# A change to a kernel

A Trainium2 kernel in raw Bass. Each change is traced through the code before it is run; then its result is given, and at the end why.

## The inputs

From the reference program:

~~~python
kernel_name = 'mk_decoder_preln_d1_seqx_r4_f136d1'
~~~

The reference program's inputs, by name, type and shape:

~~~text
x: float32 [4, 512, 256]
ctx_1024: float32 [4, 512, 256]
L0_attn_W_in: float32 [768, 256]
L0_attn_conv_w: float32 [384, 1, 4]
L0_attn_conv_b: float32 [384]
L0_attn_W_g: float32 [768, 384]
L0_attn_b_g: float32 [768]
L0_attn_forget_base: float32 [384]
L0_attn_W_out: float32 [256, 384]
L0_xattn_wq: float32 [256, 256]
L0_xattn_bq: float32 [256]
L0_xattn_wk: float32 [256, 256]
L0_xattn_bk: float32 [256]
L0_xattn_wv: float32 [256, 256]
L0_xattn_bv: float32 [256]
L0_xattn_wo: float32 [256, 256]
L0_xattn_bo: float32 [256]
L0_xattn_pos_bias: float32 [512, 512]
L0_xattn_gamma: float32 [256]
L0_xattn_beta: float32 [256]
L0_xattn_w1: float32 [256, 1024]
L0_xattn_b1: float32 [1024]
L0_xattn_w2: float32 [1024, 256]
L0_xattn_b2: float32 [256]
L0_ffn_wqkv: float32 [2, 256, 1536]
L0_ffn_q_scale: float32 [2, 64]
L0_ffn_k_scale: float32 [2, 64]
L0_ffn_wo: float32 [2, 512, 256]
L0_ffn_ln_g: float32 [2, 256]
L0_ffn_ln_b: float32 [2, 256]
L0_ffn_w1: float32 [2, 256, 1364]
L0_ffn_b1: float32 [2, 1364]
L0_ffn_w2: float32 [2, 682, 256]
L0_ffn_b2: float32 [2, 256]
~~~

## The kernel

This version passes the check below. Parts that the changes do not touch are left out, as marked.

~~~python
from contextlib import ExitStack
# ... lines 2 to 7 stand in the diff
P = 128
NB, T, D = 4, 512, 256
TT = T // P
NT = NB * TT
KD = D // P
# ... lines 13 to 17 left out
LAYERS, HEADS, DH = 2, 8, 64
INNER = HEADS * DH
KI = INNER // P
# ... lines 21 to 26 stand in the diff
BETA_EPS = 1e-6
NEG = -1e30
# ... lines 29 to 31 left out
L_G, L_B, L_B1A, L_B1G = 0, 2, 4, 10
NLCOL = 16
# ... lines 34 to 40 stand in the diff
        def signals(names):
            return [ctx.enter_context(nc.semaphore(n)) for n in names.split()]
        bank = [ctx.enter_context(nc.psum_tensor(f"bank{i}", [P, 512], F32)) for i in range(8)]
        stream = sb("stream", [P, NT, D])
        cols = sb("cols", [P, NCOL])
# ... lines 46 to 52 stand in the diff
        rstd = sb("rstd", [P, TT])
        normed = sb("normed", [P, TT, D])
        normed_t = sb("normed_t", [P, KD, T])
# ... lines 56 to 66 stand in the diff
        w_o = sb("w_o", [P, KD, D], stack=st12)
        w_1 = sb("w_1", [P, KD, FH], stack=st12)
        w_2 = sb("w_2", [P, KF, D], stack=st12)
        emb = sb("emb", [P, NT, D], stack=st12)
        ew = sb("ew", [P, TT, T], stack=st12)
        ew_t = sb("ew_t", [P, TT, T], stack=st12)
        ew_stat = sb("ew_stat", [P, TT, 2], stack=st12)
# ... lines 74 to 100 left out
        a_t = sb("a_t", [P, KD, T], stack=st2)
        a_b2 = sb("a_b2", [P, TT, D], stack=st2)
        ff = sb("ff", [P, KF, T], stack=st2)
        mixed_out = sb("mixed_out", [P, TT, D], stack=st2)
        lstats = sb("lstats", [P, 2, TT, 6], stack=st2)
        lmv = sb("lmv", [P, 2, TT, 2], stack=st2)
        lveps = sb("lveps", [P, 2, TT], stack=st2)
# ... lines 108 to 127 stand in the diff
        row_max = sb("row_max", [P, 2, HEADS])
        row_bias = sb("row_bias", [P, 2, HEADS])
        row_sum = sb("row_sum", [P, 2, HEADS])
        row_rsum = sb("row_rsum", [P, HEADS])
# ... lines 132 to 139 stand in the diff
        (n_stats, n_aggr, n_eps, n_rstd, n_norm) = signals("n_stats n_aggr n_eps n_rstd n_norm")
        (a_tp, a_tp_out, a_full, a_thf, a_th, a_gelu, a_exp, a_sq, a_beta, a_raw, a_tap0, a_tap, a_conv,
         a_xs0, a_xs, a_scan, a_gh, a_o, a_res) = signals(
            "a_tp a_tp_out a_full a_thf a_th a_gelu a_exp a_sq a_beta a_raw a_tap0 a_tap a_conv "
            "a_xs0 a_xs a_scan a_gh a_o a_res")
        (e_band, e_max, e_neg, e_exp, e_tp, e_tp_out) = signals("e_band e_max e_neg e_exp e_tp e_tp_out")
        (b_emb, b_embo, b_tp, b_tp_out, b_full, b_kmax, b_kbias, b_ek, b_ekv, b_eq, b_tk, b_tk_out, b_aft, b_den,
         b_rec, b_y, b_o, b_mix, b_ta, b_ta_out, b_relu, b_f1, b_ab2, b_f2, b_sum, b_res) = signals(
            "b_emb b_embo b_tp b_tp_out b_full b_kmax b_kbias b_ek b_ekv b_eq b_tk b_tk_out b_aft b_den b_rec "
            "b_y b_o b_mix b_ta b_ta_out b_relu b_f1 b_ab2 b_f2 b_sum b_res")
        (l_stats, l_aggr, l_eps, l_rstd, l_mid, l_out) = signals("l_stats l_aggr l_eps l_rstd l_mid l_out")
        (n_inner, b_x2, out_sum) = signals("n_inner b_x2 out_sum")
        (c_zero, c_tab, c_lcols, c_xs, c_xt, c_xt_out, c_p, c_sq, c_v, c_ss, c_clip, c_rn, c_rq, c_rope, c_add,
         c_kn, c_t, c_kt, c_qe, c_qo, c_qk, c_tt, c_nb, c_ex, c_pt, c_pt_out, c_pv, c_ri, c_on, c_ot, c_ot_out,
         c_wo, c_res) = signals(
            "c_zero c_tab c_lcols c_xs c_xt c_xt_out c_p c_sq c_v c_ss c_clip c_rn c_rq c_rope c_add c_kn c_t "
# ... lines 156 to 163 stand in the diff
        ov = out.rearrange("b (t p) d -> p (b t) d", p=P)
        cv = ctx_in.rearrange("b (t p) d -> p (b t) d", p=P)
        def wait_alone(engine, sem, value):
            engine.wait_ge(sem, value)
            if not isinstance(value, int):
                engine.nop(nofuse=True)
        @block.sync
        def _(sp):
            sp.dma_start(stream[:, 0:TT, :], xv[:, 0:TT, :]).then_inc(x0_in, 16)
            sp.dma_start(cols[:, :], cols_in).then_inc(col_in, 16)
            sp.dma_start(w_in_sb[:, :, :], w_in).then_inc(w1s_in, 16)
            sp.dma_start(w_gate_sb[:, :, :], w_gate).then_inc(wg_in, 16)
            sp.dma_start(stream[:, TT:NT, :], xv[:, TT:NT, :]).then_inc(xr_in, 16)
            sp.dma_start(w_out_sb[:, :, :], w_out).then_inc(wor_in, 16)
            sp.dma_start(ew[:, :, :], pos_bias).then_inc(pos_in, 16)
            sp.dma_start(emb[:, :, :], cv).then_inc(ctx_sem, 16)
            for n, (w, src) in enumerate(((w_k, wk), (w_v, wv), (w_q, wq), (w_o, wo_x))):
                sp.dma_start(w[:, :, :], src).then_inc(aft_in, 16)
            sp.dma_start(rows[:, :, :], rows_in).then_inc(rows_sem, 16)
            sp.dma_start(w_1[:, :, :], w1_x).then_inc(mlp_in, 16)
            sp.dma_start(w_2[:, :, :], w2_x).then_inc(mlp_in, 16)
            sp.dma_start(rope_sb[:, :, :, :], rope).then_inc(rope_in, 16)
# ... lines 186 to 196 stand in the diff
                sp.wait_ge(d_norm, 8 * m)
# ... lines 198 to 216 stand in the diff
            sp.wait_ge(out_sem, 16 * NB)
        @block.gpsimd
        def _(pool):
# ... lines 220 to 258 left out
            def add_b2(b):
                pool.wait_ge(l_out, 8 * b + 4)
                pool.wait_ge(l_mid, 8 * b)
                pool.tensor_tensor(a_b2[:, :, :], a_tok[:, :, :],
                                   rows[:, R_B2:R_B2 + 1, :].to_broadcast([P, TT, D]), ALU.add).then_inc(b_ab2, 1)
# ... lines 264 to 274 left out
            def finish(b, nxt, norm2):
# ... lines 276 to 282 left out
                if nxt:
# ... lines 284 to 286 left out
                finish(b, True, True)
# ... lines 288 to 300 stand in the diff
                pool.tensor_copy(x_tile[:, par, :], inner[:, tile, :]).then_inc(c_xs, 1)
            def rotate(n, par):
                for i, dst in enumerate((q_tok, k_tok)):
                    pool.wait_ge(c_rope, 6 * n + 3 * i + 3)
                    pool.wait_ge(c_t, 2 * n - 2) if not (isinstance(n, int) and n == 0) else None
                    pool.tensor_tensor(dst[:, par, :], rot[:, 2 * i, :], rot[:, 2 * i + 1, :], ALU.add)\
                        .then_inc(c_add, 1)
            def rnorm(n, w):
                pool.wait_ge(c_ss, n + 1)
                wait_alone(pool, c_kn, n)
                pool.tensor_scalar(norms[:, 1, :], norms[:, 0, :], 1e-24, 1.0, ALU.max, ALU.mult).then_inc(c_clip, 1)
# ... lines 312 to 316 left out
            def attention(n0, b, l, nxt):
                for w in range(TT):
                    if w == 0 or nxt:
                        v = (w + 3) % TT
                        copy_tile(n0 + w + 3, (b + (w + 3) // TT) * TT + v, (w + 3) % 2, l * NB + b + (w + 3) // TT + 1)
# ... lines 322 to 327 stand in the diff
                    .then_inc(d_eps, 1)
                pool.wait_ge(d_eps, m + 1)
                pool.tensor_tensor(rstd[:, :], var_eps[:, :], minus_half[:, 0:TT], ALU.pow).then_inc(d_rstd, 1)
            with pool.Fori(0, LAYERS) as l:
                n0 = l * NT
                pool.wait_ge(c_xt, n0)
                for w in range(3):
                    wait_alone(pool, b_res, l * NB + 1)
# ... lines 336 to 351 left out
            for b in range(NB):
                pool.wait_ge(b_res, NB * LAYERS + b + 1)
# ... lines 354 to 356 left out
        def _(dve):
            def norm(n, b, to_inner=False):
# ... lines 359 to 364 left out
                for t in range(TT):
                    dst = inner[:, b * TT + t, :] if to_inner else normed[:, t, :]
                    done = n_norm if not to_inner else n_inner if t < TT - 1 else b_res
                    dve.tensor_scalar(dst, stream[:, b * TT + t, :], mean_var[:, t, 0:1],
                                      rstd[:, t:t + 1], ALU.subtract, ALU.mult).then_inc(done, 1)
# ... lines 370 to 382 left out
            def recurrence(b):
                for j in range(KR):
                    dve.wait_ge(a_th, 3 * b + j + 1)
                    dve.scalar_tensor_tensor(th_in[:, j, :], th_in[:, j, :], 1.0, conv[:, j, :], ALU.add,
                                             ALU.mult).then_inc(a_xs0, 1)
                dve.wait_ge(a_beta, b + 1)
                for j in range(KR):
                    dve.wait_ge(a_xs0, 3 * b + j + 1)
                    dve.tensor_tensor(th_in[:, j, :], th_in[:, j, :], beta[:, j, :], ALU.mult).then_inc(a_xs, 1)
                for j in range(KR):
                    dve.wait_ge(a_xs, 3 * b + j + 1)
                    dve.tensor_tensor_scan(scanned[:, j, :], alpha[:, j, :], th_in[:, j, :], 0.0, ALU.mult,
                                           ALU.add).then_inc(a_scan, 1)
# ... lines 396 to 407 left out
            def embed(b, n):
# ... lines 409 to 416 left out
                dve.tensor_tensor(normed[:, :, :], normed[:, :, :], emb[:, tiles(b), :], ALU.add).then_inc(b_emb, 1)
            def keys_values(b):
# ... lines 419 to 426 left out
                for m in range(KD):
                    dve.wait_ge(b_kmax, 4 * b + 2 + m + 1)
                    dve.tensor_scalar(kstat[:, m, 2:3], kstat[:, m, 1:2], cols[:, C_BK + m:C_BK + m + 1], None,
                                      ALU.add).then_inc(b_kbias, 1)
                for m in range(KD):
                    dve.wait_ge(b_full, 6 * b + 2 + m + 1)
                    dve.wait_ge(b_ek, 2 * b + m + 1)
                    dve.scalar_tensor_tensor(ekv[:, m, :], bank[4 + m][:, :], cols[:, C_BV + m:C_BV + m + 1],
                                             ek[:, m, :], ALU.add, ALU.mult).then_inc(b_ekv, 1)
            def gated_ratio(b):
                for m in range(KD):
# ... lines 438 to 445 left out
                    dve.tensor_tensor(y[:, m, :], y[:, m, :], num[:, :], ALU.mult).then_inc(b_y, 1)
            def lstat(i, s, src, done, of):
                for t in range(TT):
                    dve.wait_ge(done, of + t // 2 + 1)
                    dve.bn_stats(lstats[:, s, t, :], src[:, t, :]).then_inc(l_stats, 1)
# ... lines 451 to 453 left out
            def norm_affine(i, s, src, dst):
                for t in range(TT):
                    dve.wait_ge(l_aggr, 4 * i + t + 1)
                    dve.scalar_tensor_tensor(src[:, t, :], src[:, t, :], lmv[:, s, t, 0:1], rows[:, R_GAMMA, :],
                                             ALU.subtract, ALU.mult).then_inc(l_mid, 1)
                dve.wait_ge(l_rstd, i + 1)
                for t in range(TT):
                    dve.wait_ge(l_mid, 4 * i + t + 1)
                    dve.scalar_tensor_tensor(dst[:, t, :], src[:, t, :], lrstd[:, s, t:t + 1], rows[:, R_BETA, :],
                                             ALU.mult, ALU.add).then_inc(l_out, 1)
# ... lines 464 to 488 left out
            dve.tensor_scalar(half_bf[:, :], cols[:, C_BG:C_BG + 2 * KR], 0.5, None, ALU.mult).then_inc(fb_vec, 1)
            dve.wait_ge(fb_step, 3)
            dve.wait_ge(fb_vec, 1)
            dve.tensor_tensor(fb_tmp[:, 2, :], fb_tmp[:, 2, :], fb_tmp[:, 0, :], ALU.add).then_inc(fb_vec, 1)
            dve.wait_ge(fb_vec, 3)
            dve.tensor_scalar(m4sp[:, :], fb_tmp[:, 2, :], -4.0, None, ALU.mult).then_inc(fb_vec, 1)
# ... lines 495 to 505 left out
            dve.tensor_scalar(ew_stat[:, :, 1], ew_stat[:, :, 0], -1.0, None, ALU.mult).then_inc(e_neg, 1)
# ... lines 507 to 536 left out
            def tables(l):
                for i in range(4):
                    s = qk_scale_sb[:, l, i // 2, :].unsqueeze(1)
                    src = rope_sb[:, i, :, :]
                    dst = rope_l[:, i, :, :]
                    if i % 2:
                        for lo, other in ((0, DH // 2), (DH // 2, 0)):
                            dve.tensor_tensor(dst[:, :, lo:lo + DH // 2], src[:, :, lo:lo + DH // 2],
                                              s[:, :, other:other + DH // 2].to_broadcast([P, TT, DH // 2]),
                                              ALU.mult).then_inc(c_tab, 1)
                    else:
                        dve.tensor_tensor(dst, src, s.to_broadcast([P, TT, DH]), ALU.mult).then_inc(c_tab, 1)
            def rope_products(n, w, i, first=False):
                src = bank[i][:, :].rearrange("p (h d) -> p h d", d=DH)
# ... lines 551 to 557 left out
                for lo, other in ((0, DH // 2), (DH // 2, 0)):
                    sin = rope_l[:, 2 * i + 1, w:w + 1, lo:lo + DH // 2].to_broadcast([P, HEADS, DH // 2])
                    dve.tensor_tensor(rotated[:, :, lo:lo + DH // 2], src[:, :, other:other + DH // 2], sin,
                                      ALU.mult).then_inc(c_rope, 1)
            def sum_squares(n):
                dve.wait_ge(c_sq, 2 * n + 2)
                dve.wait_ge(c_clip, n)
                dve.tensor_reduce(norms[:, 0, :], squares[:, :, :].rearrange("p i (h d) -> p (i h) d", d=DH), AX_X,
                                  ALU.add).then_inc(c_ss, 1)
            def norm_keys(n, par):
# ... lines 568 to 570 left out
                dve.tensor_tensor(k, k, norms[:, 2, HEADS:2 * HEADS].unsqueeze(2).to_broadcast([P, HEADS, DH]),
                                  ALU.mult).then_inc(c_kn, 1)
# ... lines 573 to 576 left out
            def masked(n, w, i, first=False):
# ... lines 578 to 588 left out
                dve.scalar_tensor_tensor(row_bias[:, w % 2, 2 * i:2 * i + 2], row_max[:, w % 2, 2 * i:2 * i + 2],
                                         -1.0, q_rnorm[:, w, 2 * i:2 * i + 2], ALU.mult, ALU.mult).then_inc(c_nb, 1)
# ... lines 591 to 602 left out
            def att_residual(n, tile):
                dve.wait_ge(c_wo, n + 1)
                dve.tensor_tensor(inner[:, tile, :], inner[:, tile, :], bank[2][:, 0:D], ALU.add).then_inc(c_res, 1)
            def attention(n0, b, l, nxt):
                for w in range(TT):
# ... lines 608 to 619 left out
                        rope_products(n + 2, (w + 2) % TT, 1)
# ... lines 621 to 626 stand in the diff
                        q_odd(n + 1)
                    normalise(n, w)
# ... lines 629 to 634 stand in the diff
                    dve.bn_stats(stats[:, t, 6 * i:6 * i + 6], src).then_inc(d_stats, 1)
# ... lines 636 to 639 left out
            def mlp_norm(m, b):
                dve.wait_ge(d_rstd, m + 1)
                dve.wait_ge(d_tp, 2 * m)
                for t in range(TT):
# ... lines 644 to 670 stand in the diff
                tables(l)
# ... lines 672 to 677 stand in the diff
                        rope_products(n0 + w, w, i, first=(w == 0))
# ... lines 679 to 684 stand in the diff
                attention(n0 + (NB - 1) * TT, NB - 1, l, False)
                for t in range(TT):
# ... lines 687 to 692 stand in the diff
                mlp(l * NB + NB - 1, NB - 1, False)
        @block.scalar
        def _(act):
            def transposed_out(b):
                for c in range(KD):
                    act.wait_ge(a_tp, 2 * b + c + 1)
                    act.activation(normed_t[:, c, :], bank[c][:, :], ACT.Copy).then_inc(a_tp_out, 1)
            def inputs(b):
                for j in range(KR):
                    u = 12 * b + j
                    src = bank[2 + j % 4]
                    act.wait_ge(a_full, u + 1)
                    act.activation(raw[:, j, TAPS - 1:TAPS - 1 + T], src[:, :], ACT.Copy).then_inc(a_raw, 1)
# ... lines 706 to 709 left out
                for j in range(KR):
                    act.wait_ge(a_full, 12 * b + KR + j + 1)
                    act.activation(gate_act[:, b % 2, j, :], bank[2 + (KR + j) % 4][:, :], ACT.Gelu).then_inc(a_gelu, 1)
# ... lines 713 to 750 left out
            for j in range(TT):
                act.wait_ge(e_tp, j + 1)
                act.activation(ew_t[:, j, :], bank[2 + j][:, :], ACT.Copy).then_inc(e_tp_out, 1)
            def transposed_emb(b):
                for c in range(KD):
                    act.wait_ge(b_tp, 2 * b + c + 1)
                    act.activation(normed_t[:, c, :], bank[c][:, :], ACT.Copy).then_inc(b_tp_out, 1)
# ... lines 758 to 772 left out
            def mlp(b):
                for c in range(KD):
                    act.wait_ge(b_ta, 2 * b + c + 1)
                    act.activation(a_t[:, c, :], bank[c][:, :], ACT.Copy).then_inc(b_ta_out, 1)
# ... lines 777 to 783 left out
            def mixing(b, nxt):
# ... lines 785 to 788 left out
                if nxt:
                    by_token(b + 1)
            with act.Fori(0, NB - 1) as b:
                mixing(b, True)
# ... lines 793 to 800 stand in the diff
                act.wait_ge(c_ss, n)
                act.activation(squares[:, i, :], bank[i][:, :], ACT.Square).then_inc(c_sq, 1)
            def values(n, w):
                act.wait_ge(c_p, 3 * n + 3)
                act.activation(v_tok[:, w, :], bank[0][:, :], ACT.Copy).then_inc(c_v, 1)
            def keys(n, w):
                act.wait_ge(c_t, 2 * n + 1)
                act.activation(k_t[:, :, w * P:(w + 1) * P], bank[2][:, :].rearrange("p (c t) -> p c t", t=P),
                               ACT.Copy).then_inc(c_kt, 1)
            def q_even(n):
                act.wait_ge(c_t, 2 * n + 2)
                act.activation(q_heads[0:64, :, :].rearrange("p (c e) t -> p e c t", e=2)[:, 0, :, :],
                               bank[2][0:64, :].rearrange("p (c t) -> p c t", t=P), ACT.Copy).then_inc(c_qe, 1)
# ... lines 814 to 824 left out
            def probs_transposed(n, w, i):
# ... lines 826 to 829 left out
                if w:
                    act.activation(probs_t[:, i % 2, :, :], bank[4 + i % 2][:, :].rearrange("p (c t) -> p c t", t=P),
                                   ACT.Copy).then_inc(c_pt_out, 1)
                else:
                    act.activation(probs_t[:, i % 2, 0:4:2, :],
                                   bank[4 + i % 2][:, :].rearrange("p (c t) -> p c t", t=P)[:, 0:4:2, :],
                                   ACT.Copy).then_inc(c_pt_out, 1)
# ... lines 837 to 862 left out
            def mlp_input(m):
                for c in range(KD):
# ... lines 865 to 885 stand in the diff
                    values(n0 + w, w)
                x_transposed(n0 + 2, 2)
# ... lines 888 to 895 left out
                    mlp(l * NB + b, True)
# ... lines 897 to 902 stand in the diff
                    for t in range(TT):
# ... lines 904 to 989 left out
            def keys_by_token(b):
                for i in range(4):
                    src, h = (ek, ekv)[i // 2], i % 2
# ... lines 993 to 1076 left out
            def transpose_x(n, par, free):
                for sem, v in free:
                    pe.wait_ge(sem, v)
                pe.wait_ge(c_xs, n + 1)
                for c in range(KD):
                    ins = pe.transpose(bank[2][:, c * P:(c + 1) * P], x_tile[:, par, c * P:(c + 1) * P], ident[:, :])
# ... lines 1083 to 1098 stand in the diff
                pe.wait_ge(c_kn, n + 1)
                for c in range(KI):
                    ins = pe.transpose(bank[2][:, c * P:(c + 1) * P], k_tok[:, par, c * P:(c + 1) * P], ident[:, :])
                ins.then_inc(c_t, 1)
# ... lines 1103 to 1144 left out
            def transpose_o(n, free):
                for sem, v in free:
# ... lines 1147 to 1151 left out
            def project_o(n):
# ... lines 1153 to 1155 left out
                ins.then_inc(c_wo, 1)
            def attention(n0, nxt):
                free = [(c_qe, n0 + 1), (c_qo, n0 + 1), (c_res, n0)]
                for w in range(TT):
# ... lines 1160 to 1173 left out
                    if w:
                        project_o(n - 1)
                        free = [(c_res, n)]
# ... lines 1177 to 1179 left out
                    if two and w < TT - 1:
# ... lines 1181 to 1187 stand in the diff
                    transpose_probs(n, w, 3)
                    if one:
                        transpose_q(n + 1, (w + 1) % 2)
                        free = [(c_qe, n + 2), (c_qo, n + 2)]
                    weigh_values(n, w, 3)
                    if w == TT - 1:
                        if two:
                            qkv(n + 2, (w + 2) % TT, 2)
                        transpose_o(n, free)
                        project_o(n)
            def transpose_mlp(m):
                pe.wait_ge(d_norm, 8 * m + 8)
                for c in range(KD):
                    for t in range(TT):
# ... lines 1202 to 1218 stand in the diff
                for k in range(KH):
# ... lines 1220 to 1228 stand in the diff
                mlp_down(m, 0)
                mlp_down(m, 1)
                if nxt:
# ... lines 1232 to 1253 stand in the diff
                mlp(l * NB + NB - 1, False)
def _chunks(w):
    k, n = w.shape
    return w.reshape(k // P, P, n).transpose(1, 0, 2)
def _columns(v):
    return v.reshape(-1, P).T
def kernel(**inputs):
# ... lines 1261 to 1270 left out
    rows = np.broadcast_to(np.stack([a["L0_xattn_bo"], a["L0_xattn_gamma"], a["L0_xattn_beta"],
# ... lines 1272 to 1276 left out
    lcols = np.stack([np.concatenate([
# ... lines 1278 to 1280 left out
    qk_scale = np.broadcast_to(np.stack([a["L0_ffn_q_scale"], a["L0_ffn_k_scale"]], axis=1), (P, LAYERS, 2, DH))
# ... lines 1282 to 1289 left out
    scale = np.concatenate([scale, scale], axis=-1)
    sign = np.concatenate([-np.ones(DH // 2, f32), np.ones(DH // 2, f32)])
    cos, sin = np.cos(freqs), np.sin(freqs) * sign
    rope = np.stack([cos * scale, sin * scale, cos / scale, sin / scale]).astype(f32)
    rope = rope.reshape(4, TT, P, DH).transpose(2, 0, 1, 3)
    w2 = np.zeros((LAYERS, KH * P, D), f32)
# ... lines 1296 to 1301 stand in the diff
        "w_out": _chunks(a["L0_attn_W_out"].T),
        "wq": _chunks(a["L0_xattn_wq"]), "wk": _chunks(a["L0_xattn_wk"]), "wv": _chunks(a["L0_xattn_wv"]),
# ... lines 1304 to 1311 stand in the diff
        v = np.ascontiguousarray(v)
        arrays[f"in_{name}_dram"] = v
        args.append(nc.dram_tensor(f"in_{name}_dram", v.shape, mybir.dt.from_np(v.dtype), kind="ExternalInput").ap())
    args.append(nc.dram_tensor("out_0_dram", (NB, T, D), F32, kind="ExternalOutput").ap())
# ... lines 1316 to 1319 left out
~~~

## The check

Each version is built for the chip and then run in the instruction-level simulator with its race detector on. The run must end, and the outputs must be finite and agree with the reference within bounds. A version can fail by a data race, a semaphore race, a deadlock, NaN or inf, wrong values, a read of memory that it has not written, or a refusal by the build. The simulator fills memory that was never written with NaN and refuses most reads of bytes that still belong to an earlier tile. The race detector takes semaphore waits and drains, with what follows from them, as order. Queue order serves between TensorE's matmuls and transposes, except in the row-tile case below; on another engine it does not order a compute instruction's write after an earlier compute instruction's read, whatever the distance. It also counts as data races, when nothing orders them, two engines on one PSUM bank and 32-partition quadrant, reads included; two matmuls from different row tiles of one tiling mode into one bank and quadrant; and two Pool instructions in which different Q7 cores both read or both write the same 16 partitions, the cores being counted from each operand's start partition. A wait on an engine's compute instruction covers its earlier compute instructions. Most reads of SBUF or PSUM bytes last written under another tensor's name are refused, padding included.

## Change 1, to the kernel above

~~~diff
--- before.py
+++ after.py
@@ -2,6 +2,7 @@
 import concourse.bass as bass
 from concourse import mybir
 F32 = mybir.dt.float32
+F32R = mybir.dt.float32r
 ALU = mybir.AluOpType
 ACT = mybir.ActivationFunctionType
 AX_X = mybir.AxisListType.X
@@ -21,6 +22,11 @@
 HID = 682
 KH = 6
 HLAST = HID - (KH - 1) * P
+WM_PIECES = 3
+WM_PIECE = 356
+WM_QUARTER = WM_PIECES * WM_PIECE
+W1_COLS, W2_COLS = KD * 2 * HID, KH * D
+WM_COLS = NB * WM_QUARTER
 BAND = 64
 QK_SCALE = 8.0
 LN_EPS = 1e-5
@@ -34,7 +40,7 @@
 R_BO, R_GAMMA, R_BETA, R_B2 = range(4)
 TQC, TQS, TKC, TKS = range(4)
 def build(nc, stages, x, ctx_in, cols_in, rows_in, w_in, w_gate, w_out, wq, wk, wv, wo_x, pos_bias,
-          w1_x, w2_x, lcols_in, qk_scale, rope, wqkv, wo_l, w1_l, w2_l, out):
+          w1_x, w2_x, lcols_in, qk_scale, rope, wqkv, wo_l, wm_l, out):
     with ExitStack() as ctx:
         def sb(name, shape, dt=F32, stack=ctx):
             return stack.enter_context(nc.sbuf_tensor(name, shape, dt))
@@ -46,7 +52,6 @@
         ident = sb("ident", [P, P])
         minus_half = sb("minus_half", [P, 2 * HEADS])
         mask = sb("mask", [P, 2 * P])
-        rows = sb("rows", [P, 4, D])
         stats = sb("stats", [P, TT, 12])
         mean_var = sb("mean_var", [P, TT, 2])
         var_eps = sb("var_eps", [P, TT])
@@ -56,11 +61,12 @@
         lcols_all = sb("lcols_all", [P, LAYERS, NLCOL])
         lcols = sb("lcols", [P, NLCOL])
         inner = sb("inner", [P, NT, D])
-        wqkv_sb = sb("wqkv_sb", [P, KD, 3 * INNER])
+        w_stage = sb("w_stage", [P, KD * 3 * INNER])
         wo_sb = sb("wo_sb", [P, KI, D])
         qk_scale_sb = sb("qk_scale_sb", [P, LAYERS, 2, DH])
         rope_sb = sb("rope_sb", [P, 4, TT, DH])
         st12 = ExitStack()
+        rows = sb("rows", [P, 4, D], stack=st12)
         w_q = sb("w_q", [P, KD, D], stack=st12)
         w_k = sb("w_k", [P, KD, D], stack=st12)
         w_v = sb("w_v", [P, KD, D], stack=st12)
@@ -108,20 +114,20 @@
         lrstd = sb("lrstd", [P, 2, TT], stack=st2)
         st2.close()
         st12.close()
-        w1_sb = sb("w1_sb", [P, KD, 2 * HID])
-        w2_sb = sb("w2_sb", [P, KH, D])
+        wqkv_hi = sb("wqkv_hi", [P, KD, 3 * INNER], F32R)
+        wqkv_lo = sb("wqkv_lo", [P, KD, 3 * INNER], F32R)
+        wm_hi = sb("wm_hi", [P, WM_COLS], F32R)
+        wm_lo = sb("wm_lo", [P, WM_COLS], F32R)
         x_tile = sb("x_tile", [P, 2, D])
-        x_t = sb("x_t", [P, KD, T + 1])
+        x_hi = sb("x_hi", [P, KD * (T + 1)], F32R)
+        x_lo = sb("x_lo", [P, KD * (T + 1)], F32R)
         rope_l = sb("rope_l", [P, 4, TT, DH])
         squares = sb("squares", [P, 2, INNER])
         norms = sb("norms", [P, 3, 2 * HEADS])
         q_rnorm = sb("q_rnorm", [P, 4, HEADS])
-        rot = sb("rot", [P, 4, INNER])
         q_tok = sb("q_tok", [P, 2, INNER])
         k_tok = sb("k_tok", [P, 2, INNER])
         q_heads = sb("q_heads", [P, HEADS, P])
-        k_t = sb("k_t", [P, KI, T])
-        v_tok = sb("v_tok", [P, TT, INNER])
         scores = sb("scores", [P, 2, 2, 2 * P])
         probs = sb("probs", [P, 2, 2, 2 * P])
         probs_t = sb("probs_t", [P, 2, 4, P])
@@ -132,8 +138,18 @@
         o_tok = sb("o_tok", [P, INNER])
         o_t = sb("o_t", [P, KI, P])
         shifted = sb("shifted", [P, TT, P])
-        gelu = sb("gelu", [P, 2, T])
-        hidden = sb("hidden", [P, KH, T])
+        h_hi = sb("h_hi", [P, KD, T], F32R)
+        h_lo = sb("h_lo", [P, KD, T], F32R)
+        last_hi = sb("last_hi", [P, T], F32R)
+        last_lo = sb("last_lo", [P, T], F32R)
+        st_att = ExitStack()
+        rot = sb("rot", [P, 4, INNER], stack=st_att)
+        k_t = sb("k_t", [P, KI, T], stack=st_att)
+        v_tok = sb("v_tok", [P, TT, INNER], stack=st_att)
+        st_att.close()
+        hidden = sb("hidden", [P, 2, T])
+        hidden_hi = sb("hidden_hi", [P, KH - 1, T], F32R)
+        hidden_lo = sb("hidden_lo", [P, KH - 1, T], F32R)
         (x0_in, xr_in, col_in, w1s_in, wg_in, wor_in, aft_in, ctx_sem, pos_in, mlp_in, rows_sem) = signals(
             "x0_in xr_in col_in w1s_in wg_in wor_in aft_in ctx_sem pos_in mlp_in rows_sem")
         (pool_ready, fb_step, fb_vec, ready_consts) = signals("pool_ready fb_step fb_vec ready_consts")
@@ -156,8 +172,11 @@
             "c_kt c_qe c_qo c_qk c_tt c_nb c_ex c_pt c_pt_out c_pv c_ri c_on c_ot c_ot_out c_wo c_res")
         (d_shift, d_stats, d_aggr, d_eps, d_rstd, d_norm, d_tp, d_tp_out, d_w1, d_gelu, d_act, d_w2, d_res0) = signals(
             "d_shift d_stats d_aggr d_eps d_rstd d_norm d_tp d_tp_out d_w1 d_gelu d_act d_w2 d_res0")
-        (rope_in, watt_in, wmlp_in) = signals("rope_in watt_in wmlp_in")
+        (rope_in, wqkv_in, wo_in, wm_in, wq_hi, wq_lo, wm_copied, wm_split, c_xt_lo, d_full, d_in_hi, d_in_lo,
+         d_hi) = signals(
+            "rope_in wqkv_in wo_in wm_in wq_hi wq_lo wm_copied wm_split c_xt_lo d_full d_in_hi d_in_lo d_hi")
         (out_sem,) = signals("out_sem")
+        C_ZERO = 6
         tiles = lambda b: bass.ts(b, TT) if not isinstance(b, int) else slice(b * TT, (b + 1) * TT)
         block = ctx.enter_context(nc.Block())
         xv = x.rearrange("b (t p) d -> p (b t) d", p=P)
@@ -186,11 +205,13 @@
             sp.dma_start(qk_scale_sb[:, :, :, :], qk_scale).then_inc(rope_in, 16)
             sp.dma_start(lcols_all[:, :, :], lcols_in).then_inc(rope_in, 16)
             def load_att(l):
-                sp.dma_start(wqkv_sb[:, :, :], wqkv[l]).then_inc(watt_in, 16)
-                sp.dma_start(wo_sb[:, :, :], wo_l[l]).then_inc(watt_in, 16)
-            def load_mlp(l):
-                sp.dma_start(w1_sb[:, :, :], w1_l[l]).then_inc(wmlp_in, 16)
-                sp.dma_start(w2_sb[:, :, :], w2_l[l]).then_inc(wmlp_in, 16)
+                sp.dma_start(w_stage[:, :], wqkv[l].rearrange("p k n -> p (k n)")).then_inc(wqkv_in, 16)
+                if l:
+                    sp.wait_ge(c_wo, l * NT)
+                sp.dma_start(wo_sb[:, :, :], wo_l[l]).then_inc(wo_in, 16)
+            def load_mlp(l, b):
+                sp.dma_start(w_stage[:, 0:WM_QUARTER], wm_l[l, :, b * WM_QUARTER:(b + 1) * WM_QUARTER])\
+                    .then_inc(wm_in, 16)
             def shift(l, b):
                 m = l * NB + b
                 sp.wait_ge(c_res, l * NT + b * TT + TT)
@@ -198,19 +219,19 @@
                 sp.dma_start(shifted[1:P, :, :], inner[0:P - 1, b * TT:(b + 1) * TT, P:D]).then_inc(d_shift, 16)
                 sp.dma_start(shifted[0:1, 1:TT, :], inner[P - 1:P, b * TT:(b + 1) * TT - 1, P:D]).then_inc(d_shift, 16)
             load_att(0)
-            sp.wait_ge(b_res, NB)
-            load_mlp(0)
-            sp.wait_ge(c_zero, 4)
+            sp.wait_ge(c_zero, C_ZERO)
             for l in range(LAYERS):
+                sp.wait_ge(wq_lo, 2 * 3 * (l + 1))
                 for b in range(NB):
+                    if b:
+                        sp.wait_ge(wm_split, WM_PIECES * (l * NB + b))
+                    load_mlp(l, b)
+                shift(l, 0)
+                if l < LAYERS - 1:
+                    sp.wait_ge(wm_split, WM_PIECES * NB * (l + 1))
+                    load_att(l + 1)
+                for b in range(1, NB):
                     shift(l, b)
-                    if l == 0 and b == 0:
-                        sp.wait_ge(c_p, 3 * NT)
-                        sp.wait_ge(c_wo, NT)
-                        load_att(1)
-                if l == 0:
-                    sp.wait_ge(d_w2, TT * NB)
-                    load_mlp(1)
             for b in range(NB):
                 sp.wait_ge(out_sum, b + 1)
                 sp.dma_start(ov[:, b * TT:(b + 1) * TT, :], stream[:, b * TT:(b + 1) * TT, :]).then_inc(out_sem, 16)
@@ -288,13 +309,25 @@
             finish(NB - 2, True, False)
             finish(NB - 1, False, False)
             pool.wait_ge(b_res, NB)
-            pool.memset(x_t[:, 1, 0:1], 0.0).then_inc(c_zero, 1)
+            pool.memset(x_hi[:, T:T + 1].bitcast(F32), 0.0).then_inc(c_zero, 1)
+            pool.memset(x_lo[:, T:T + 1].bitcast(F32), 0.0).then_inc(c_zero, 1)
             pool.memset(q_heads[:, :, :], 0.0).then_inc(c_zero, 1)
-            pool.wait_ge(c_zero, 2)
-            pool.memset(hidden[32:64, KH - 1, :], 1.0).then_inc(c_zero, 1)
             pool.wait_ge(c_zero, 3)
+            pool.memset(last_hi[32:64, :].bitcast(F32), 1.0).then_inc(c_zero, 1)
+            pool.wait_ge(c_zero, 4)
+            pool.memset(last_lo[32:64, :].bitcast(F32), 0.0).then_inc(c_zero, 1)
+            pool.wait_ge(c_zero, 5)
             pool.memset(shifted[0:1, 0, :], 0.0).then_inc(c_zero, 1)
-            pool.wait_ge(c_zero, 4)
+            pool.wait_ge(c_zero, 6)
+            def split_mlp_weights(l, b, piece):
+                m = l * NB + b
+                src = w_stage[:, piece * WM_PIECE:(piece + 1) * WM_PIECE]
+                dst = bass.ds(b * WM_QUARTER + piece * WM_PIECE, WM_PIECE)
+                wait_alone(pool, wm_in, 16 * m + 16)
+                pool.tensor_copy(wm_hi[:, dst], src).then_inc(wm_copied, 1)
+                pool.wait_ge(wm_copied, WM_PIECES * m + piece + 1)
+                pool.tensor_tensor(wm_lo[:, dst], src, wm_hi[:, dst].bitcast(F32), ALU.subtract)\
+                    .then_inc(wm_split, 1)
             def copy_tile(n, tile, par, batch_done):
                 pool.wait_ge(b_res, batch_done)
                 wait_alone(pool, c_xt, n - 1) if not (isinstance(n, int) and n == 0) else None
@@ -322,6 +355,8 @@
                     if w < 2 or nxt:
                         rotate(n0 + w + 2, w % 2)
                         rnorm(n0 + w + 2, (w + 2) % TT)
+                    if w:
+                        split_mlp_weights(l, b, w - 1)
             def mlp_rstd(m):
                 wait_alone(pool, d_aggr, 4 * m + 4)
                 pool.tensor_scalar(var_eps[:, :], mean_var[:, :, 1], 1.0, LN_EPS, ALU.mult, ALU.add)\
@@ -621,6 +656,8 @@
                     if w:
                         att_residual(n - 1, b * TT + w - 1)
                     masked(n, w, 3)
+                    if w < 1 or nxt:
+                        x_low(n + 3, (w + 3) % TT)
                     if two:
                         sum_squares(n + 2)
                     if one:
@@ -629,6 +666,13 @@
                     if w == TT - 1:
                         o_transposed(n)
                         att_residual(n, b * TT + w)
+            def x_low(n, w):
+                dve.wait_ge(c_xt_out, n + 1)
+                columns = slice(w * P, (w + 1) * P)
+                dve.tensor_tensor(x_lo[:, :].rearrange("p (c t) -> p c t", t=T + 1)[:, :, columns],
+                                  bank[2][:, 0:KD * P].rearrange("p (c t) -> p c t", t=P),
+                                  x_hi[:, :].bitcast(F32).rearrange("p (c t) -> p c t", t=T + 1)[:, :, columns],
+                                  ALU.subtract).then_inc(c_xt_lo, 1)
             def mlp_stats(m, b, t):
                 dve.wait_ge(d_shift, 32 * m + 32)
                 for i, src in enumerate((inner[:, b * TT + t, 0:P], shifted[:, t, :])):
@@ -644,27 +688,42 @@
                     for i, src in enumerate((inner[:, b * TT + t, 0:P], shifted[:, t, :])):
                         dve.tensor_scalar(normed[:, t, i * P:(i + 1) * P], src, mean_var[:, t, 0:1],
                                           rstd[:, t:t + 1], ALU.subtract, ALU.mult).then_inc(d_norm, 1)
+            def input_low(m):
+                for c in range(KD):
+                    dve.wait_ge(d_in_hi, 2 * m + c + 1)
+                    dve.tensor_tensor(h_lo[:, c, :], normed_t[:, c, :], h_hi[:, c, :].bitcast(F32), ALU.subtract)\
+                        .then_inc(d_in_lo, 1)
             def mlp(m, b, nxt):
+                def low(j):
+                    r = P if j < KH - 1 else HLAST
+                    hi, lo = (hidden_hi[:, j, :], hidden_lo[:, j, :]) if j < KH - 1 else (last_hi, last_lo)
+                    dve.wait_ge(d_hi, KH * m + j + 1)
+                    dve.tensor_tensor(lo[0:r, :], hidden[0:r, j % 2, :], hi[0:r, :].bitcast(F32), ALU.subtract)\
+                        .then_inc(d_act, 1)
                 for j in range(KH):
                     r = P if j < KH - 1 else HLAST
                     dve.wait_ge(d_w1, 2 * (KH * m + j) + 2)
                     dve.wait_ge(d_gelu, KH * m + j + 1)
-                    dve.scalar_tensor_tensor(hidden[0:r, j, :], bank[3 + 2 * (j % 2)][0:r, :],
-                                             lcols[0:r, L_B1A + j:L_B1A + j + 1], gelu[0:r, j % 2, :], ALU.add,
-                                             ALU.mult).then_inc(d_act, 1)
+                    dve.scalar_tensor_tensor(hidden[0:r, j % 2, :], bank[3 + 2 * (j % 2)][0:r, :],
+                                             lcols[0:r, L_B1A + j:L_B1A + j + 1], hidden[0:r, j % 2, :], ALU.add,
+                                             ALU.mult).then_inc(d_full, 1)
+                    if j:
+                        low(j - 1)
                     if nxt:
                         if j < TT:
                             mlp_stats(m + 1, b + 1, j)
                         if j == TT:
                             mlp_aggr(m + 1)
+                low(KH - 1)
                 if nxt:
                     mlp_norm(m + 1, b + 1)
+                    input_low(m + 1)
                 for h in range(2):
                     dve.wait_ge(d_w2, TT * m + 2 * h + 2)
                     s = inner[:, bass.ds(b * TT + 2 * h, 2), :]
                     dve.tensor_tensor(s, s, bank[6 + h][:, :].rearrange("p (t d) -> p t d", t=2), ALU.add)\
                         .then_inc((d_res0, b_res)[h], 1)
-            dve.wait_ge(c_zero, 4)
+            dve.wait_ge(c_zero, C_ZERO)
             dve.wait_ge(rope_in, 48)
             with dve.Fori(0, LAYERS) as l:
                 n0 = l * NT
@@ -672,6 +731,15 @@
                 dve.wait_ge(d_gelu, KH * NB * l)
                 dve.tensor_copy(lcols[:, :], lcols_all[:, l, :]).then_inc(c_lcols, 1)
                 dve.wait_ge(c_tab, 6 * l + 6)
+                for i in range(3):
+                    for k in range(KD):
+                        cols_i = slice(i * INNER, (i + 1) * INNER)
+                        dve.wait_ge(wq_hi, 6 * l + 2 * i + k + 1)
+                        dve.tensor_tensor(wqkv_lo[:, k, cols_i],
+                                          w_stage[:, :].rearrange("p (k n) -> p k n", k=KD)[:, k, cols_i],
+                                          wqkv_hi[:, k, cols_i].bitcast(F32), ALU.subtract).then_inc(wq_lo, 1)
+                    if i < 2:
+                        x_low(n0 + i, i)
                 for w in range(2):
                     dve.wait_ge(c_add, 2 * n0 + 2 * w)
                     for i in range(2):
@@ -679,6 +747,7 @@
                     sum_squares(n0 + w)
                     if w == 0:
                         norm_keys(n0, 0)
+                x_low(n0 + 2, 2)
                 q_odd(n0)
                 with dve.Fori(0, NB - 1) as b:
                     attention(n0 + b * TT, b, l, True)
@@ -687,6 +756,7 @@
                     mlp_stats(l * NB, 0, t)
                 mlp_aggr(l * NB)
                 mlp_norm(l * NB, 0)
+                input_low(l * NB)
                 wait_alone(dve, c_lcols, l + 1)
                 with dve.Fori(0, NB - 1) as b:
                     mlp(l * NB + b, b, True)
@@ -793,8 +863,8 @@
             mixing(NB - 1, False)
             def x_transposed(n, w):
                 act.wait_ge(c_xt, n + 1)
-                act.activation(x_t[:, 0, w * P:(w + 1) * P], bank[2][:, 0:P], ACT.Copy)
-                act.activation(x_t[:, 1, w * P + 1:(w + 1) * P + 1], bank[2][:, P:2 * P], ACT.Copy)\
+                act.activation(x_hi[:, :].rearrange("p (c t) -> p c t", t=T + 1)[:, :, w * P:(w + 1) * P],
+                               bank[2][:, 0:KD * P].rearrange("p (c t) -> p c t", t=P), ACT.Copy)\
                     .then_inc(c_xt_out, 1)
             def square(n, i):
                 act.wait_ge(c_p, 3 * n + i + 1)
@@ -865,21 +935,34 @@
                     act.wait_ge(d_tp, 2 * m + c + 1)
                     act.activation(normed_t[:, c, :], bank[c][:, :], ACT.Identity, bias=lcols[:, L_B + c:L_B + c + 1],
                                    scale=lcols[:, L_G + c:L_G + c + 1]).then_inc(d_tp_out, 1)
+                for c in range(KD):
+                    act.wait_ge(d_tp_out, 2 * m + c + 1)
+                    act.activation(h_hi[:, c, :], normed_t[:, c, :], ACT.Copy).then_inc(d_in_hi, 1)
             def mlp(m, nxt):
                 for j in range(KH):
                     r = P if j < KH - 1 else HLAST
                     act.wait_ge(d_w1, 2 * (KH * m + j) + 1)
                     if j >= 2:
                         act.wait_ge(d_act, KH * m + j - 1)
-                    act.activation(gelu[0:r, j % 2, :], bank[2 + 2 * (j % 2)][0:r, :], ACT.Gelu,
+                    act.activation(hidden[0:r, j % 2, :], bank[2 + 2 * (j % 2)][0:r, :], ACT.Gelu,
                                    bias=lcols[0:r, L_B1G + j:L_B1G + j + 1]).then_inc(d_gelu, 1)
+                    hi = hidden_hi[:, j, :] if j < KH - 1 else last_hi
+                    act.wait_ge(d_full, KH * m + j + 1)
+                    act.activation(hi[0:r, :], hidden[0:r, j % 2, :], ACT.Copy).then_inc(d_hi, 1)
                 if nxt:
                     mlp_input(m + 1)
-            act.wait_ge(c_zero, 4)
+            act.wait_ge(c_zero, C_ZERO)
             with act.Fori(0, LAYERS) as l:
                 n0 = l * NT
-                for w in range(2):
-                    x_transposed(n0 + w, w)
+                act.wait_ge(wqkv_in, 16 * l + 16)
+                for i in range(3):
+                    for k in range(KD):
+                        cols_i = slice(i * INNER, (i + 1) * INNER)
+                        act.activation(wqkv_hi[:, k, cols_i],
+                                       w_stage[:, :].rearrange("p (k n) -> p k n", k=KD)[:, k, cols_i],
+                                       ACT.Copy).then_inc(wq_hi, 1)
+                    if i < 2:
+                        x_transposed(n0 + i, i)
                 for w in range(2):
                     square(n0 + w, 0)
                     square(n0 + w, 1)
@@ -897,6 +980,10 @@
                 mlp(l * NB + NB - 1, False)
         @block.tensor
         def _(pe):
+            def product(out, terms):
+                for i, (stationary, moving) in enumerate(terms):
+                    ins = pe.matmul(out, stationary, moving, start=(i == 0), stop=(i == len(terms) - 1))
+                return ins
             def transpose_in(b):
                 pe.wait_ge(n_norm, 4 * b + 4)
                 for c in range(KD):
@@ -1083,16 +1170,16 @@
                 ins.then_inc(c_xt, 1)
             def qkv(n, w, i, first=False):
                 if i == 0:
-                    pe.wait_ge(c_xt_out, n + 1)
+                    pe.wait_ge(c_xt_lo, n + 1)
                     pe.wait_ge(c_v, n)
                 elif i == 1:
                     pe.wait_ge(c_rope, 6 * n)
                 else:
                     pe.wait_ge(c_rope, 6 * n + 3)
-                for k in range(KD):
-                    ins = pe.matmul(bank[i % 2][:, :], x_t[:, k, w * P:(w + 1) * P],
-                                    wqkv_sb[:, k, i * INNER:(i + 1) * INNER], start=(k == 0), stop=(k == KD - 1))
-                ins.then_inc(c_p, 1)
+                product(bank[i % 2][:, :], [
+                    (x[:, k * T + w * P:k * T + (w + 1) * P], m[:, k, i * INNER:(i + 1) * INNER])
+                    for k in range(KD)
+                    for x, m in ((x_hi, wqkv_hi), (x_hi, wqkv_lo), (x_lo, wqkv_hi))]).then_inc(c_p, 1)
             def transpose_k(n, par, free):
                 for sem, v in free:
                     pe.wait_ge(sem, v)
@@ -1181,7 +1268,7 @@
                         qkv(n + 2, (w + 2) % TT, 2)
                     if three:
                         transpose_x(n + 3, (w + 3) % 2, free)
-                        free = [(c_xt_out, n + 4)]
+                        free = [(c_xt_lo, n + 4)]
                     if one:
                         transpose_k(n + 1, (w + 1) % 2, free)
                     weigh_values(n, w, 2)
@@ -1202,17 +1289,19 @@
                         ins = pe.transpose(bank[c][:, t * P:(t + 1) * P], normed[:, t, c * P:(c + 1) * P],
                                            ident[:, :])
                     ins.then_inc(d_tp, 1)
+            w1_hi, w1_lo = (w[:, 0:W1_COLS].rearrange("p (k n) -> p k n", k=KD) for w in (wm_hi, wm_lo))
+            w2_hi, w2_lo = (w[:, W1_COLS:W1_COLS + W2_COLS].rearrange("p (k n) -> p k n", k=KH)
+                            for w in (wm_hi, wm_lo))
             def mlp_up(m):
-                pe.wait_ge(d_tp_out, 2 * m + 2)
+                pe.wait_ge(d_in_lo, 2 * m + 2)
                 for j in range(KH):
                     r = P if j < KH - 1 else HLAST
                     for g, c0 in enumerate((HID, 0)):
                         if j >= 2:
-                            pe.wait_ge((d_gelu, d_act)[g], KH * m + j - 1)
-                        for k in range(KD):
-                            ins = pe.matmul(bank[2 + 2 * (j % 2) + g][0:r, :], w1_sb[:, k, c0 + j * P:c0 + j * P + r],
-                                            normed_t[:, k, :], start=(k == 0), stop=(k == KD - 1))
-                        ins.then_inc(d_w1, 1)
+                            pe.wait_ge((d_gelu, d_full)[g], KH * m + j - 1)
+                        product(bank[2 + 2 * (j % 2) + g][0:r, :], [
+                            (w[:, k, c0 + j * P:c0 + j * P + r], h[:, k, :]) for k in range(KD)
+                            for w, h in ((w1_hi, h_hi), (w1_hi, h_lo), (w1_lo, h_hi))]).then_inc(d_w1, 1)
             def mlp_down(m, t):
                 if t % 2 == 0:
                     pe.wait_ge((d_res0, b_res)[t // 2], m if t == 0 else m + NB)
@@ -1220,9 +1309,11 @@
                     if t == 0:
                         pe.wait_ge(d_act, KH * m + k + 1)
                     r = P if k < KH - 1 else HLAST + 1
-                    ins = pe.matmul(bank[6 + t // 2][:, (t % 2) * D:(t % 2 + 1) * D],
-                                    hidden[0:r, k, t * P:(t + 1) * P], w2_sb[0:r, k, :], start=(k == 0),
-                                    stop=(k == KH - 1))
+                    hi, lo = (hidden_hi[:, k, :], hidden_lo[:, k, :]) if k < KH - 1 else (last_hi, last_lo)
+                    for h, w in ((hi, w2_hi), (hi, w2_lo), (lo, w2_hi)):
+                        ins = pe.matmul(bank[6 + t // 2][:, (t % 2) * D:(t % 2 + 1) * D],
+                                        h[0:r, t * P:(t + 1) * P], w[0:r, k, :], start=(k == 0 and w is w2_hi and h is hi),
+                                        stop=(k == KH - 1 and h is lo))
                 ins.then_inc(d_w2, 1)
             def mlp(m, nxt):
                 mlp_up(m)
@@ -1232,22 +1323,24 @@
                     transpose_mlp(m + 1)
                 mlp_down(m, 2)
                 mlp_down(m, 3)
-            pe.wait_ge(c_zero, 4)
+            pe.wait_ge(c_zero, C_ZERO)
             with pe.Fori(0, LAYERS) as l:
                 n0 = l * NT
-                pe.wait_ge(watt_in, 32 * l + 32)
+                pe.wait_ge(wo_in, 16 * l + 16)
                 transpose_x(n0, 0, [])
-                transpose_x(n0 + 1, 1, [(c_xt_out, n0 + 1)])
+                transpose_x(n0 + 1, 1, [(c_xt_lo, n0 + 1)])
                 for w in range(2):
                     for i in range(3):
+                        if w == 0:
+                            pe.wait_ge(wq_lo, 6 * l + 2 * i + 2)
                         qkv(n0 + w, w, i)
-                transpose_x(n0 + 2, 0, [(c_xt_out, n0 + 2)])
-                transpose_k(n0, 0, [(c_xt_out, n0 + 3)])
+                transpose_x(n0 + 2, 0, [(c_xt_lo, n0 + 2)])
+                transpose_k(n0, 0, [(c_xt_lo, n0 + 3)])
                 transpose_q(n0, 0)
                 with pe.Fori(0, NB - 1) as b:
                     attention(n0 + b * TT, True)
                 attention(n0 + (NB - 1) * TT, False)
-                pe.wait_ge(wmlp_in, 32 * l + 32)
+                pe.wait_ge(wm_split, WM_PIECES * NB * l + WM_PIECES * NB)
                 transpose_mlp(l * NB)
                 with pe.Fori(0, NB - 1) as b:
                     mlp(l * NB + b, True)
@@ -1296,6 +1389,8 @@
     w2[:, :HID] = a["L0_ffn_w2"]
     w2[:, HID] = a["L0_ffn_b2"]
     layer = lambda w: np.stack([_chunks(w[l]) for l in range(LAYERS)])
+    wm = np.concatenate([layer(a["L0_ffn_w1"]).reshape(LAYERS, P, -1), layer(w2).reshape(LAYERS, P, -1)], axis=2)
+    wm = np.pad(wm, ((0, 0), (0, 0), (0, WM_COLS - wm.shape[2])))
     named = {
         "x": a["x"], "ctx": a["ctx_1024"], "cols": cols, "rows": rows,
         "w_in": _chunks(a["L0_attn_W_in"].T), "w_gate": _chunks(a["L0_attn_W_g"].T),
@@ -1304,8 +1399,7 @@
         "wo_x": _chunks(a["L0_xattn_wo"]), "pos_bias": _chunks(a["L0_xattn_pos_bias"]),
         "w1_x": _chunks(a["L0_xattn_w1"]), "w2_x": _chunks(a["L0_xattn_w2"]),
         "lcols": lcols, "qk_scale": qk_scale, "rope": rope,
-        "wqkv": layer(a["L0_ffn_wqkv"]), "wo_l": layer(a["L0_ffn_wo"]), "w1_l": layer(a["L0_ffn_w1"]),
-        "w2_l": layer(w2)}
+        "wqkv": layer(a["L0_ffn_wqkv"]), "wo_l": layer(a["L0_ffn_wo"]), "wm_l": wm}
     nc = _bacc.Bacc("TRN2", target_bir_lowering=False, num_devices=1)
     arrays, args = {}, []
     for name, v in named.items():
~~~

### Trace

1. Hunks in order.
- F32R and piece constants: WM_PIECES 3, WM_PIECE 356, WM_QUARTER 1068, WM_COLS 4272.
- `build` takes one packed `wm_l`; `rows` moves to `st12`; `wqkv_sb` becomes `w_stage`.
- New hi/lo tensors; `gelu` goes; `rot`, `k_t`, `v_tok` sit in `st_att`, whose bytes `hidden*` reuse.
- New semaphores; `c_zero` reaches 6.
- Sync: staged loads through `w_stage`. Pool: memsets, `split_mlp_weights`.
- DVE: `x_low`, `input_low`, `low`, `wqkv_lo`. ACT: hi copies.
- PE: three-term products on new waits. Host: packed weights.

2. Space, in floats per partition.
- Lasting tensors: stream 4096, ident 128, minus_half 16, mask 256, statistics 64, normed pair 2048, lcols pair 48, inner 4096, w_stage 3072, wo_sb 1024, qk_scale 256, rope 1024. That is 16128 plus `cols`.
- Last phase: wqkv pair 6144, wm pair 8544, x_tile 512, x pair 2052, rope_l 1024, squares 1024, norms and q_rnorm 80, q_tok/k_tok/q_heads 3072, scores/probs/probs_t 3072, row vectors 56, o_tok/o_t/shifted 1536, h pair 2048, last pair 1024, attention region 6144. That is 36332.
- The sum is 52460 floats, or 209840 bytes, against about 208 KiB = 212992. `NCOL` is not printed, but about 3,000 bytes leave room for about 750 columns, less padding. It fits narrowly.

3. Does the flat `x_hi` keep the token shift? ACT writes chunk c at `c*513 + w*128`; PE reads `k*512 + w*128`. For k=1, w=0 the read is 512..639: column 512 is the zeroed `T:T+1`, and 513 holds token 0. For w=3 the read is 896..1023, and the write reached 1024. Each k=1 column reads the previous token, as before. Every byte read is written under `x_hi`.

4. Does `x_low` collide on bank 2? It waits `c_xt_out` at n+1, so ACT's read is over, and PE's next bank-2 write waits `c_xt_lo`.
- Start: PE waits n0+1, n0+2, n0+3, and DVE supplies them after i=0, after i=1 and after the two rope rounds.
- Rope for tile 1 needs only qkv of tiles 0 and 1, which precede `transpose_x(n0 + 2...)`.
- In attention `if w < 1 or nxt` matches Pool's `w == 0 or nxt`.
- Overwritten `x_lo` columns had readers earlier on PE than the transpose behind `c_xt`. Parts of the ACT and PE attention order are left out; the printed waits make no cycle.

5. `w_stage` reuse. For l=0, ACT makes six copies and DVE six subtractions, each waiting its `wq_hi`; `wq_lo >= 6` therefore covers both readers before `load_mlp(0, 0)`. Loads b=1..3 wait `wm_split` 3, 6, 9; `load_att(1)` waits 12. Pool's subtraction waits `wm_copied`, so the copy is covered too. Each quarter has pieces at w=1,2,3, also in the last batch, because `if w:` does not depend on `nxt`. PE waits 12, then 24. Used columns are 2728 + 1536 = 4264 of 4272; the host pads eight.

6. Can layer 1's split overwrite `wm_hi` while layer 0's last MLP reads it? `b_res` alone reaches only 6 at w=1. Yet Pool first runs `rotate(n0 + 2...)`, which waits layer-1 `c_rope`. DVE's rope follows PE's qkv, queued after every layer-0 MLP matmul. The Trainium skill states that MATMULs complete in program order, so the overwrite is ordered.

7. Is there a cycle over Sync? `shift(0, 0)` now comes after `load_mlp(0, 3)`, which needs `wm_split` 9, from attention on batch 2. Attention needs no shift. `load_att(1)` then waits `c_wo` 16, also attention only, before shifts 1 to 3. DVE's `mlp_stats` of batch 0 needs only shift 0. The chain moves forward.

8. Overlay of `hidden*` on `rot`, `k_t`, `v_tok`: 1024 + 2560 + 2560 = 6144 = 3 × 2048. The first `hidden` write waits `d_w1`, hence `d_in_lo` and all attention work on DVE and PE, and Pool's last add through the transposes PE waited for. In layer 1 `rot` is written after DVE's last `d_w2` wait, which follows PE's `d_act` waits and so DVE's own reads in `low`. `k_t` and `v_tok` writes wait `c_t` and `c_p`. Every `hidden` slot is rewritten before reading: 128 rows for j<5, 42 for j=5.

9. MLP pipeline. j=0: gelu to slot 0, product (`d_full` 1), ACT copy (`d_hi` 1). j=1: slot 1, product, then `low(0)` gives `d_act` 1. j=2: ACT waits `d_act` KH*m+1 before reusing slot 0, and DVE issues `low(0)` before the j=2 product. j=5: ACT waits for `low(3)`; `low(5)` follows the loop. Bank 3 or 5 is reused after `d_full`, bank 2 or 4 after `d_gelu`. The next batch's slots wait on `d_w1`, hence `d_in_lo`, issued after `low(5)`. PE does `transpose_mlp(m+1)` before `mlp_down(m, 2)`, so `input_low(m+1)` can finish before DVE waits `d_w2`.

10. `normed_t` and `h_hi`: ACT's copy waits `d_tp_out`, DVE's low part waits `d_in_hi`, and PE waits `d_in_lo`. The next rewrite waits `d_tp` from PE after `mlp_up`.

11. Accumulation flags in `mlp_down`: at k=0 only (hi, w2_hi) starts, because (hi, w2_lo) fails `w is w2_hi` and (lo, w2_hi) fails `h is hi`. The stop is at k=5 with lo. The skill's `first_mm` clearing harms nothing here, since each half-bank group ends before the next begins.

12. Bias row: `HLAST` = 42, and 43 rows are read. Row 42 of `last_hi` keeps 1.0 and of `last_lo` 0.0, from memsets on rows 32..63; later writes stop at row 41. Pool waits 3, 4, 5 separate memsets whose cores differ, and all consumers wait 6.

13. Operands and values: matmul inputs are F32R on both sides, and reads for subtraction are bitcast to F32. The omitted term lo·lo is second order. The memsets write F32 bit patterns of 0 and 1 into F32R tensors; the Trainium skill does not say that a build objects. `rows` serves the cross-attention phase, so its place in `st12` outlives its printed uses, and new writers wait `c_zero` after `b_res` NB.

14. Nothing found stands as a fault. The riskiest access is the layer-1 write of `wm_hi`, closed by `pool.wait_ge(c_rope, 6 * n + 3 * i + 3)`. The remaining doubts are the narrow space and F32R rules of the builder. The forecast is a pass.

Verdict before the run: it passes the check (chance of passing: 80 in 100).

### Result

The version passed the check.

## Why change 1 passed

A near version failed with a data race:

~~~text
RaceCondition: Serialization hazard (Pool instruction with Q7 core 2 writing SBUF partitions 32-47 then Pool instruction with Q7 core 0 writing SBUF partitions 32-47): the earlier instruction is Pool instruction #70 and engine Pool is only synchronized with Pool instructions through #67 when the current instruction issues; two Q7 cores both reading, or both writing, the same 16 SBUF partitions at the same time can corrupt data and hang the Pool engine (seen on trn2 hardware). Make the Pool engine wait for the earlier instruction's completion before it issues the current one.
Earlier instruction:
[cut]
~~~

From that version to this one:

~~~diff
--- before.py
+++ after.py
@@ -313,7 +313,11 @@
             pool.memset(x_lo[:, T:T + 1].bitcast(F32), 0.0).then_inc(c_zero, 1)
             pool.memset(q_heads[:, :, :], 0.0).then_inc(c_zero, 1)
+            pool.wait_ge(c_zero, 3)
             pool.memset(last_hi[32:64, :].bitcast(F32), 1.0).then_inc(c_zero, 1)
+            pool.wait_ge(c_zero, 4)
             pool.memset(last_lo[32:64, :].bitcast(F32), 0.0).then_inc(c_zero, 1)
+            pool.wait_ge(c_zero, 5)
             pool.memset(shifted[0:1, 0, :], 0.0).then_inc(c_zero, 1)
+            pool.wait_ge(c_zero, 6)
             def split_mlp_weights(l, b, piece):
                 m = l * NB + b
~~~

The place most easily broken is the run of Pool memsets with different start partitions. In a Pool instruction the Q7 cores are counted from the operand's start partition, which the message shows: core 2 writes partitions 32-47 in one memset and core 0 writes the same partitions in the next.

`pool.memset(q_heads[:, :, :], 0.0)` starts at 0, so core 2 has partitions 32-47. `pool.memset(last_hi[32:64, :].bitcast(F32), 1.0)` starts at 32, so core 0 has them. Without a wait both cores may write those partitions at once, though the tensors differ. The near version lacks all four waits and was refused; its message likely names this pair.

Here `pool.wait_ge(c_zero, 3)` stands between the two. `x_hi`, `x_lo` and `q_heads` give three increments, so 3 means all are complete. The wait for 4 separates the two memsets at partition 32, which use the same core map. The wait for 5 precedes `shifted[0:1, 0, :]`, on partition 0 alone. It also completes both memsets at 32, so the core map may return to start 0 there. The wait for 6 adds only the memset of `shifted`, before the later Pool work.

The GPSIMD page of the Trainium skill agrees that consecutive Pool instructions are no barrier between cores.

On a chip. No chip run of this version is shown, and a pass in the simulator leaves that open.

The trace in hindsight. The forecast was right. Step 12 decided it: "Pool waits 3, 4, 5 separate memsets whose cores differ", with consumers waiting for 6. As a reason this is imprecise for one wait: the two memsets either side of the wait for 4 both start at partition 32, so their cores do not differ; the waits for 3 and 5 carry the core change from and to start 0, since 5 increments already complete both memsets at 32. Recounted and holding: 16128 + 36332 = 52460 floats, 209840 bytes; 4264 used of 4272 columns; 1024 + 2560 + 2560 = 6144. The pass settles the doubts over narrow space and the F32R memsets for the build. Step 2 rested on the unprinted `NCOL`, step 4 on attention order partly left out; step 13's remark on `rows` uses only printed uses.

To carry over. When a change adds Pool memsets that start at another partition, count the Q7 cores from each operand's start, and check for a completion wait wherever two Pool instructions, neighbouring or not, have different cores both reading or both writing the same 16 partitions, even in different tensors.
